# Moving the softplus tail of the delta projection from the Vector engine to GpSimd, with the side schedule re-timed around it

A Trainium2 kernel in raw Bass, reviewed for correctness before it was run.

## The reference

~~~python
import numpy as np
import jax
import jax.numpy as jnp
def _softmax(x, axis=-1):
    return jax.nn.softmax(x, axis=axis)
def _gelu(x):
    return jax.nn.gelu(x, approximate=True)
def _silu(x):
    return jax.nn.silu(x)
def _sigmoid(x):
    return jax.nn.sigmoid(x)
def _layernorm(x, axis=-1, eps=1e-05):
    m = jnp.mean(x, axis=axis, keepdims=True)
    v = jnp.var(x, axis=axis, keepdims=True)
    return (x - m) / jnp.sqrt(v + eps)
def _scatter_add(tgt, idx, src, axis=0):
    return tgt.at[idx].add(src)
def _segment_sum(src, seg, n):
    return jax.ops.segment_sum(src, seg, n)
kernel_name = 'mk_adaln_d1_jaxref_r4_c5a041'
def setup_inputs(seed: int=0):
    np.random.seed(seed)
    _w = jnp.asarray
    def _L0_attn_setup():
        import jax, jax.numpy as jnp
        import numpy as np
        D = 256
        E = 2 * D
        N = 64
        R = D // 16
        K = 4
        BATCH, L = (2, 512)
        LN_EPS = 1e-05
        def _layernorm(x, w, b):
            mu = x.mean(-1, keepdims=True)
            var = ((x - mu) ** 2).mean(-1, keepdims=True)
            return (x - mu) * jax.lax.rsqrt(var + LN_EPS) * w + b
        def _silu(x):
            return x * jax.nn.sigmoid(x)
        def _mamba(x, W_in, conv_w, conv_b, W_xp, W_dt, dt_b, A_log, Dp, W_out):
            Bsz = x.shape[0]
            xz = x @ W_in.T
            xp, z = jnp.split(xz, 2, axis=-1)
            xc = jax.lax.conv_general_dilated(xp.transpose(0, 2, 1), conv_w[:, None, :], window_strides=(1,), padding=[(K - 1, 0)], dimension_numbers=('NCH', 'OIH', 'NCH'), feature_group_count=E)
            xc = _silu(xc.transpose(0, 2, 1) + conv_b)
            x_dbl = xc @ W_xp.T
            dt_lo, Bm, Cm = (x_dbl[..., :R], x_dbl[..., R:R + N], x_dbl[..., R + N:])
            dt = jax.nn.softplus(dt_lo @ W_dt.T + dt_b)
            A = -jnp.exp(A_log)
            def step(h, inp):
                xt, dtt, Bt, Ct = inp
                dA = jnp.exp(dtt[:, :, None] * A)
                h = dA * h + (dtt * xt)[:, :, None] * Bt[:, None, :]
                y = jnp.einsum('ben,bn->be', h, Ct)
                return (h, y)
            h0 = jnp.zeros((Bsz, E, N), x.dtype)
            xs = (xc.transpose(1, 0, 2), dt.transpose(1, 0, 2), Bm.transpose(1, 0, 2), Cm.transpose(1, 0, 2))
            _, ys = jax.lax.scan(step, h0, xs)
            y = ys.transpose(1, 0, 2) + xc * Dp
            y = y * _silu(z)
            return y @ W_out.T
        key = jax.random.key(seed)
        ks = jax.random.split(key, 20)
        s_in = 0.02
        def mamba_params(k):
            kk = jax.random.split(k, 8)
            a_init = jnp.log(jnp.broadcast_to(jnp.arange(1, N + 1, dtype=jnp.float32), (E, N)))
            return dict(W_in=jax.random.normal(kk[0], (2 * E, D), jnp.float32) * s_in, conv_w=jax.random.normal(kk[1], (E, K), jnp.float32) * 0.1, conv_b=jnp.zeros((E,), jnp.float32), W_xp=jax.random.normal(kk[2], (R + 2 * N, E), jnp.float32) * s_in, W_dt=jax.random.normal(kk[3], (E, R), jnp.float32) * 0.1, dt_b=jnp.log(jnp.expm1(jax.random.uniform(kk[4], (E,), jnp.float32, 0.001, 0.1))), A_log=a_init, D=jnp.ones((E,), jnp.float32), W_out=jax.random.normal(kk[5], (D, E), jnp.float32) * s_in)
        p1 = mamba_params(ks[1])
        p2 = mamba_params(ks[2])
        inp = {'x': jax.random.normal(ks[0], (BATCH, L, D), jnp.float32), 'ln1_w': jnp.ones((D,), jnp.float32), 'ln1_b': jnp.zeros((D,), jnp.float32), 'ln2_w': jnp.ones((D,), jnp.float32), 'ln2_b': jnp.zeros((D,), jnp.float32)}
        for pre, p in (('m1_', p1), ('m2_', p2)):
            for k2, v in p.items():
                inp[pre + k2] = v
        return inp
    _L0_attn_in = _L0_attn_setup()
    def _L0_ffn_setup():
        import jax, jax.numpy as jnp
        import numpy as np
        D_IN, D_HID = (256, 1024)
        def _ternary(key, shape):
            return jax.random.randint(key, shape, -1, 2).astype(jnp.float32)
        def _tlin(x, w, s):
            return jnp.einsum('bsi,oi->bso', x, w) * s
        key = jax.random.key(seed)
        ks = jax.random.split(key, 12)
        inv = lambda fan: 1.0 / np.sqrt(fan).astype(np.float32)
        return {'x': jax.random.normal(ks[0], (4, 512, D_IN), dtype=jnp.float32), 'w1_w': _ternary(ks[1], (D_HID, D_IN)), 'w1_s': jax.random.uniform(ks[2], (D_HID,), dtype=jnp.float32) * inv(D_IN), 'w2_w': _ternary(ks[3], (D_HID, D_IN)), 'w2_s': jax.random.uniform(ks[4], (D_HID,), dtype=jnp.float32) * inv(D_IN), 'h1_w': _ternary(ks[5], (D_HID, D_HID)), 'h1_s': jax.random.uniform(ks[6], (D_HID,), dtype=jnp.float32) * inv(D_HID), 'h2_w': _ternary(ks[7], (D_HID, D_HID)), 'h2_s': jax.random.uniform(ks[8], (D_HID,), dtype=jnp.float32) * inv(D_HID), 'w3_w': _ternary(ks[9], (D_IN, D_HID)), 'w3_s': jax.random.uniform(ks[10], (D_IN,), dtype=jnp.float32) * inv(D_HID)}
    _L0_ffn_in = _L0_ffn_setup()
    _L0_c = _w((lambda *s: np.random.randn(*s).astype(np.float32) * 0.05)(16, 256))
    _L0_wmod = _w((lambda *s: np.random.randn(*s).astype(np.float32) * 0.05)(256, 6 * 256) * 256 ** (-0.5))
    _d = {'L0_attn_x': _L0_attn_in['x'], 'L0_attn_ln1_w': _L0_attn_in['ln1_w'], 'L0_attn_ln1_b': _L0_attn_in['ln1_b'], 'L0_attn_ln2_w': _L0_attn_in['ln2_w'], 'L0_attn_ln2_b': _L0_attn_in['ln2_b'], 'L0_attn_m1_W_in': _L0_attn_in['m1_W_in'], 'L0_attn_m1_conv_w': _L0_attn_in['m1_conv_w'], 'L0_attn_m1_conv_b': _L0_attn_in['m1_conv_b'], 'L0_attn_m1_W_xp': _L0_attn_in['m1_W_xp'], 'L0_attn_m1_W_dt': _L0_attn_in['m1_W_dt'], 'L0_attn_m1_dt_b': _L0_attn_in['m1_dt_b'], 'L0_attn_m1_A_log': _L0_attn_in['m1_A_log'], 'L0_attn_m1_D': _L0_attn_in['m1_D'], 'L0_attn_m1_W_out': _L0_attn_in['m1_W_out'], 'L0_attn_m2_W_in': _L0_attn_in['m2_W_in'], 'L0_attn_m2_conv_w': _L0_attn_in['m2_conv_w'], 'L0_attn_m2_conv_b': _L0_attn_in['m2_conv_b'], 'L0_attn_m2_W_xp': _L0_attn_in['m2_W_xp'], 'L0_attn_m2_W_dt': _L0_attn_in['m2_W_dt'], 'L0_attn_m2_dt_b': _L0_attn_in['m2_dt_b'], 'L0_attn_m2_A_log': _L0_attn_in['m2_A_log'], 'L0_attn_m2_D': _L0_attn_in['m2_D'], 'L0_attn_m2_W_out': _L0_attn_in['m2_W_out'], 'L0_ffn_w1_w': _L0_ffn_in['w1_w'], 'L0_ffn_w1_s': _L0_ffn_in['w1_s'], 'L0_ffn_w2_w': _L0_ffn_in['w2_w'], 'L0_ffn_w2_s': _L0_ffn_in['w2_s'], 'L0_ffn_h1_w': _L0_ffn_in['h1_w'], 'L0_ffn_h1_s': _L0_ffn_in['h1_s'], 'L0_ffn_h2_w': _L0_ffn_in['h2_w'], 'L0_ffn_h2_s': _L0_ffn_in['h2_s'], 'L0_ffn_w3_w': _L0_ffn_in['w3_w'], 'L0_ffn_w3_s': _L0_ffn_in['w3_s'], 'L0_c': _L0_c, 'L0_wmod': _L0_wmod}
    _x0 = _d['L0_attn_x']
    _d['L0_attn_x'] = jax.random.normal(jax.random.fold_in(jax.random.key(seed), 1), (16, 512, 256), dtype=_x0.dtype)
    del _x0
    return _d
def reference(L0_attn_x, L0_attn_ln1_w, L0_attn_ln1_b, L0_attn_ln2_w, L0_attn_ln2_b, L0_attn_m1_W_in, L0_attn_m1_conv_w, L0_attn_m1_conv_b, L0_attn_m1_W_xp, L0_attn_m1_W_dt, L0_attn_m1_dt_b, L0_attn_m1_A_log, L0_attn_m1_D, L0_attn_m1_W_out, L0_attn_m2_W_in, L0_attn_m2_conv_w, L0_attn_m2_conv_b, L0_attn_m2_W_xp, L0_attn_m2_W_dt, L0_attn_m2_dt_b, L0_attn_m2_A_log, L0_attn_m2_D, L0_attn_m2_W_out, L0_ffn_w1_w, L0_ffn_w1_s, L0_ffn_w2_w, L0_ffn_w2_s, L0_ffn_h1_w, L0_ffn_h1_s, L0_ffn_h2_w, L0_ffn_h2_s, L0_ffn_w3_w, L0_ffn_w3_s, L0_c, L0_wmod):
    def _L0_attn_ref(x, ln1_w, ln1_b, ln2_w, ln2_b, m1_W_in, m1_conv_w, m1_conv_b, m1_W_xp, m1_W_dt, m1_dt_b, m1_A_log, m1_D, m1_W_out, m2_W_in, m2_conv_w, m2_conv_b, m2_W_xp, m2_W_dt, m2_dt_b, m2_A_log, m2_D, m2_W_out):
        import jax, jax.numpy as jnp
        import numpy as np
        D = 256
        E = 2 * D
        N = 64
        R = D // 16
        K = 4
        BATCH, L = (2, 512)
        LN_EPS = 1e-05
        def _layernorm(x, w, b):
            mu = x.mean(-1, keepdims=True)
            var = ((x - mu) ** 2).mean(-1, keepdims=True)
            return (x - mu) * jax.lax.rsqrt(var + LN_EPS) * w + b
        def _silu(x):
            return x * jax.nn.sigmoid(x)
        def _mamba(x, W_in, conv_w, conv_b, W_xp, W_dt, dt_b, A_log, Dp, W_out):
            Bsz = x.shape[0]
            xz = x @ W_in.T
            xp, z = jnp.split(xz, 2, axis=-1)
            xc = jax.lax.conv_general_dilated(xp.transpose(0, 2, 1), conv_w[:, None, :], window_strides=(1,), padding=[(K - 1, 0)], dimension_numbers=('NCH', 'OIH', 'NCH'), feature_group_count=E)
            xc = _silu(xc.transpose(0, 2, 1) + conv_b)
            x_dbl = xc @ W_xp.T
            dt_lo, Bm, Cm = (x_dbl[..., :R], x_dbl[..., R:R + N], x_dbl[..., R + N:])
            dt = jax.nn.softplus(dt_lo @ W_dt.T + dt_b)
            A = -jnp.exp(A_log)
            def step(h, inp):
                xt, dtt, Bt, Ct = inp
                dA = jnp.exp(dtt[:, :, None] * A)
                h = dA * h + (dtt * xt)[:, :, None] * Bt[:, None, :]
                y = jnp.einsum('ben,bn->be', h, Ct)
                return (h, y)
            h0 = jnp.zeros((Bsz, E, N), x.dtype)
            xs = (xc.transpose(1, 0, 2), dt.transpose(1, 0, 2), Bm.transpose(1, 0, 2), Cm.transpose(1, 0, 2))
            _, ys = jax.lax.scan(step, h0, xs)
            y = ys.transpose(1, 0, 2) + xc * Dp
            y = y * _silu(z)
            return y @ W_out.T
        xn = _layernorm(x, ln1_w, ln1_b)
        x1 = _mamba(xn, m1_W_in, m1_conv_w, m1_conv_b, m1_W_xp, m1_W_dt, m1_dt_b, m1_A_log, m1_D, m1_W_out)
        xr = jnp.flip(xn, axis=1)
        x2 = jnp.flip(_mamba(xr, m2_W_in, m2_conv_w, m2_conv_b, m2_W_xp, m2_W_dt, m2_dt_b, m2_A_log, m2_D, m2_W_out), axis=1)
        x_mamba = _layernorm(x1 + x2, ln2_w, ln2_b)
        return x_mamba + xn
    def _L0_ffn_ref(x, w1_w, w1_s, w2_w, w2_s, h1_w, h1_s, h2_w, h2_s, w3_w, w3_s):
        import jax, jax.numpy as jnp
        import numpy as np
        D_IN, D_HID = (256, 1024)
        def _ternary(key, shape):
            return jax.random.randint(key, shape, -1, 2).astype(jnp.float32)
        def _tlin(x, w, s):
            return jnp.einsum('bsi,oi->bso', x, w) * s
        h = jax.nn.silu(_tlin(x, w1_w, w1_s)) * _tlin(x, w2_w, w2_s)
        h = jax.nn.gelu(_tlin(h, h1_w, h1_s), approximate=False)
        h = jax.nn.gelu(_tlin(h, h2_w, h2_s), approximate=False)
        return _tlin(h, w3_w, w3_s)
    x = L0_attn_x
    mod = (_silu(L0_c) @ L0_wmod).reshape(L0_c.shape[0], 6, 1, -1)
    sa, ca, ga, sb, cb, gb = (mod[:, 0], mod[:, 1], mod[:, 2], mod[:, 3], mod[:, 4], mod[:, 5])
    ga = (2 * (ga >= 0) - 1) * jnp.maximum(jnp.abs(ga), 0.25)
    gb = (2 * (gb >= 0) - 1) * jnp.maximum(jnp.abs(gb), 0.25)
    h = _layernorm(x, axis=-1) * (1 + ca) + sa
    x = x + ga * _L0_attn_ref(h, L0_attn_ln1_w, L0_attn_ln1_b, L0_attn_ln2_w, L0_attn_ln2_b, L0_attn_m1_W_in, L0_attn_m1_conv_w, L0_attn_m1_conv_b, L0_attn_m1_W_xp, L0_attn_m1_W_dt, L0_attn_m1_dt_b, L0_attn_m1_A_log, L0_attn_m1_D, L0_attn_m1_W_out, L0_attn_m2_W_in, L0_attn_m2_conv_w, L0_attn_m2_conv_b, L0_attn_m2_W_xp, L0_attn_m2_W_dt, L0_attn_m2_dt_b, L0_attn_m2_A_log, L0_attn_m2_D, L0_attn_m2_W_out)
    h = _layernorm(x, axis=-1) * (1 + cb) + sb
    x = x + gb * _L0_ffn_ref(h, L0_ffn_w1_w, L0_ffn_w1_s, L0_ffn_w2_w, L0_ffn_w2_s, L0_ffn_h1_w, L0_ffn_h1_s, L0_ffn_h2_w, L0_ffn_h2_s, L0_ffn_w3_w, L0_ffn_w3_s)
    return x
_drawn_inputs = setup_inputs
def setup_inputs(seed=0):
    import zlib
    import numpy as np
    out = dict(_drawn_inputs(seed))
    spreads = {'L0_attn_ln1_w': (1.0, 0.2),
     'L0_attn_ln1_b': (0.0, 0.1),
     'L0_attn_ln2_w': (1.0, 0.2),
     'L0_attn_ln2_b': (0.0, 0.1),
     'L0_attn_m1_conv_b': (0.0, 0.1),
     'L0_attn_m1_D': (1.0, 0.2),
     'L0_attn_m2_conv_b': (0.0, 0.1),
     'L0_attn_m2_D': (1.0, 0.2)}
    factors = {}
    for name, (base, spread) in spreads.items():
        noise = np.random.default_rng([zlib.crc32(name.encode()), seed]).standard_normal(out[name].shape)
        drawn = base * np.exp(spread * noise) if base else spread * noise
        out[name] = jnp.asarray(drawn.astype(out[name].dtype))
    for name, factor in factors.items():
        out[name] = (out[name] * factor).astype(out[name].dtype)
    return out
~~~

## The kernel before

This version passed the check below.

Parts that the change does not touch are left out, as marked.

~~~python
from contextlib import ExitStack
import concourse.bass as bass
from concourse import mybir
F32 = mybir.dt.float32
F32R = mybir.dt.float32r
ALU = mybir.AluOpType
ACT = mybir.ActivationFunctionType
P = 128
BATCH, T, D = 16, 512, 256
E = 2 * D
N = 64
RANK = D // 16
HID = 1024
TAPS = 4
EPS = 1e-5
EC = E // P
DC = D // P
HC = HID // P
TT = T // P
PAD = TAPS - 1
UNITS = 2 * N
HALVES = 2 * UNITS
NG, NN, EG = 16, 4, 32
JC = P // EG
PASSES = 2 * EC
DRIVE_RING, STATE_RING, ROW_RING, V_RING, V_AHEAD, POOL_AHEAD = 2, 4, 2, 2, 5, 3
PE_UNITS = tuple(range(1, UNITS, 2))
DVE_UNITS = tuple(range(0, UNITS, 2))
TH = T // 2
NO_CARRY = 1e34
SETUP = 24
KIND_PARTS = {
    "pre": ("next",),
    "first": ("o0", "p1", "next"),
    "mid": ("early", "o0", "late", "p1", "next"),
    "last": ("early", "o0", "late", "p1"),
    "tail": ("early", "late"),
}
SCAN_PARTS = ("first", "mid", "last")
P1_AT, X_AT, NEXT_AT, O0_AT = 12, 64, 80, 68
PASS_AT, FIRST_PASS_AT = (3, 5, 7, 9), (118, 119, 120, 121)
O1_AT, MIX_AT, N_AT, PRE_AT = 3, 15, 24, (5, 7, 14)
FFN_AT = (("early", 26, 38, 55, 72), ("late", 77, 89, 106, 123))
UT_AT = (121, 10, 26, 41, 57, 73, 78, 97)
GAPS = {"p1": 3, "next": 3}
def projection_steps(part, s):
    gap = GAPS[part]
    pe = [(s, part, "T0", 1), (s + 1, part, "T1", 1)]
    act = [(s, part, "T0", 1), (s + 1, part, "T1", 1)]
    dve = []
    for m in range(EC):
        x = s + 2 + gap * m
        pe.append((x, part, f"X{m}", 1))
        act.append((x, part, f"X{m}", 1))
        pe += [(x + 1 + i, part, f"K{m}", i) for i in range(2)]
        act.append((x + 2, part, f"K{m}", 1))
    s += 2 + gap * (EC - 1)
    act.append((s + 3, part, "xc", 1))
    pe += [(s + 4, part, "BC", 0), (s + 5, part, "BC", 1)]
    act.append((s + 5, part, "BC", 1))
    dve.append((s + 6, part, "BC", 1))
    pe += [(s + 7, part, "CL", 0), (s + 8, part, "CL", 1)]
    act.append((s + 8, part, "CL", 2))
    pe += [(s + 9, part, "BT", 0), (s + 10, part, "BT", 1)]
    act.append((s + 10, part, "BT", 1))
    for m in range(EC):
        pe.append((s + 11 + m, part, f"D{m}", 1))
        act.append((s + 11 + m, part, f"D{m}", 2))
    act += [(s + 15, part, "exp", 1), (s + 15, part, "one", 1)]
    dve.append((s + 17, part, "rest", 2))
    act.append((s + 18, part, "ln", 1))
    dve += [(s + 19, part, "dt", 1), (s + 22, part, "cut", 1)]
    pool = [(s + 20, part, "ua", 1), (s + 21, part, "ub", 1)]
    for m in range(EC):
        pe.append((s + 22 + m, part, f"Z{m}", 1))
        act.append((s + 22 + m, part, f"Z{m}", 1))
    act.append((s + 26, part, "sz", 1))
    return pe, act, dve, pool
def norm_steps(part, name, s):
    dve = [(s, part, name + "_stats", TT), (s + 1, part, name + "_aggr", TT)]
    if name == "x":
        dve += [(s + 4, part, "x_scale", 1), (s + 5, part, "x_shift", 1)]
    return [(s + 2, part, name + "_rstd", 9)], [(s + 3, part, name + "_norm", TT)], dve
def side_steps():
    pe_p, act, dve, pe_q, pool = [], [], [], [], []
    for c in range(EC):
        dve.append((NG * (c + 1), "o0", f"Y0{c}", 1))
        dve.append((NG * (EC + c + 1), "o0", f"Y1{c}", 1) if c < EC - 1 else (0, "early", f"Y1{c}", 1))
    for i, name in enumerate(("O1a", "O1b")):
        pe_q += [(O1_AT + 2 * i, "early", name, 0), (O1_AT + 1 + 2 * i, "early", name, 1)]
        dve.append((O1_AT + 2 + 2 * i, "early", name, 1))
    pool += [(at, "early", f"pre{i}", 1) for i, at in enumerate(PRE_AT)]
    dve.append((MIX_AT, "early", "mix", 1))
    pool.append((MIX_AT + 1, "early", "mixed", 1))
    for k in range(DC):
        pe_q.append((N_AT + k, "early", f"N{k}", 1))
        act.append((N_AT + k, "early", f"N{k}", 1))
    for i, (part, f_at, h_at, g_at, w_at) in enumerate(FFN_AT):
        for m in range(HC):
            pe_q.append((f_at + m, part, f"F{i}{m}", 1))
# ... lines 101 to 132 left out
PE_P, PE_Q, ACT_SIDE, DVE_SIDE, POOL_SIDE = side_steps()
CROWDED = tuple(u for u in DVE_UNITS if sum(x[0] in (u, u + 1) for x in PE_P + PE_Q) > 2)
# ... lines 135 to 142 left out
CHUNKS = chunks()
# ... lines 144 to 170 left out
def adaln_kernel(nc, x, win, wxp, wdt, wout, f1, h1, h2, w3, cols, rows, c_t, wmod, consts, spread_rows, out):
    ctx = ExitStack()
    with ctx:
        def sb(name, shape, dt=F32):
            return ctx.enter_context(nc.sbuf_tensor(name, shape, dt))
        def sem(name):
            return ctx.enter_context(nc.semaphore(name))
        skip_dram = nc.dram_tensor("skip_diag", (2, P, EC * P), F32, kind="Internal").ap()
        conv_dram = nc.dram_tensor("conv_taps", (2, P, EC * TAPS * P), F32, kind="Internal").ap()
        mod_dram = nc.dram_tensor("mod_rows", (BATCH, 6, D), F32, kind="Internal").ap()
        modc_dram = nc.dram_tensor("mod_cols", (BATCH, P, 2 * DC), F32, kind="Internal").ap()
        xn_dram = nc.dram_tensor("xn_rows", (BATCH, T, D), F32, kind="Internal").ap()
        ud_dram = nc.dram_tensor("ud_rows", (2, E, 2, T), F32, kind="Internal").ap()
        bc_dram = nc.dram_tensor("bc_rows", (2, N, T), F32, kind="Internal").ap()
# ... lines 185 to 251 left out
        driven = ctx.enter_context(nc.psum_tensor("driven", [P, DRIVE_RING, 2, T], F32))
        y_ps = ctx.enter_context(nc.psum_tensor("y_ps", [P, T], F32))
        b_ps = ctx.enter_context(nc.psum_tensor("b_ps", [P, T], F32))
        p_ps = ctx.enter_context(nc.psum_tensor("p_ps", [P, T], F32))
        q_ps = ctx.enter_context(nc.psum_tensor("q_ps", [P, T], F32))
# ... lines 257 to 361 left out
        def _(sp):
# ... lines 363 to 385 left out
            def load_wp(at, part, c):
                d = 1 if part == "p1" else 0
                if c == 0:
                    if part == "p1":
                        wait(pe_p.sem, pe_p.before(at))
                    elif at.kind != "pre":
                        wait(pe_p.sem, pe_p.done(at, "o0", "O0b"))
                else:
                    wait(pe_p.sem, pe_p.done(at, part, "X3"))
# ... lines 395 to 402 left out
            def load_conv(at, part):
                if at.kind != "pre":
                    wait(ud_out.sem, ud_out.before(at) if part == "p1" else ud_out.done(at, "p1", "ud"))
                d = 1 if part == "p1" else 0
                sp.dma_start(dt_sb[:].rearrange("p c t -> p (c t)"), conv_dram[d]).then_inc(conv_in.sem, 16)
            def load_skip(at, part):
                d = 1 if part == "o0" else 0
# ... lines 410 to 412 left out
            def load_wxp(at, part):
                d = 1 if part == "p1" else 0
                if at.kind != "pre":
                    if d == 0:
                        wait(dve_side.sem, dve_side.done(at, "o0", f"Y0{EC - 1}"))
                    elif at.kind != "first":
                        wait(dve_side.sem, dve_side.done(at, "early", f"Y1{EC - 1}"))
                sp.dma_start(wxp_sb[d], wxp[:, d]).then_inc(wxp_in.sem, 16)
            def load_chunk(at, i):
# ... lines 422 to 442 left out
            def load_u(at, nth):
                if nth % EC == 0:
                    wait(ud_out.sem, ud_out.done(at, "p1" if nth else "next", "ud"))
                if at.kind != "pre":
                    wait(pe_p.sem, pe_p.done(at, "o0", f"UT{(nth - 1) % PASSES}") if nth != 1 else pe_p.before(at))
                sp.dma_start(u_nat[:], ud_dram[nth // EC, nth % EC * P:(nth % EC + 1) * P, 0, :]).then_inc(u_in.sem, 16)
            def store_bc(at, part):
# ... lines 450 to 452 left out
                sp.dma_start(bc_dram[1 if part == "p1" else 0], c_sb).then_inc(bc_out.sem, 16)
            def store_ud(at, part, m):
                d = 1 if part == "p1" else 0
                if m == 0:
                    if at.kind != "pre":
                        wait(scanned, of_body(at, HALVES, 0 if d else 2 * N) + DRIVE_RING)
                    wait(dve_side.sem, dve_side.done(at, part, "cut"))
                to = ud_dram[d, m * P:(m + 1) * P]
                sp.dma_start(to[:, 0, :], u_sb[:, m, :]).then_inc(ud_out.sem, 16)
                sp.dma_start(to[:, 1, :], dt_sb[:, m, :]).then_inc(ud_out.sem, 16)
            def load_pass(at, nth, j):
                if j == 0:
# ... lines 465 to 472 left out
            def load_next(at):
                if at.kind != "pre":
                    wait(pe_p.sem, pe_p.done(at, "p1", "T1"))
                    wait(xn_out.sem, xn_out.before(at))
                    wait(dve_side.sem, dve_side.before(at))
                nxt = at.b + 1
                sp.dma_start(xa[:], rows_of(x, nxt)).then_inc(x_in.sem, 16)
# ... lines 480 to 493 left out
            def store_out(at):
                wait(pool_side.sem, pool_side.done(at, "late", "add1"))
                sp.dma_start(rows_of(out, at.b - 1), x_q[:]).then_inc(out_stored.sem, 16)
            def body(at):
                for unit in range(UNITS):
                    if unit == 3 and at.has("early"):
                        load_previous(at)
                    for i, c in enumerate(CHUNKS):
                        if c[0] == unit and at.has(c[1]):
                            load_chunk(at, i)
                    if at.has("next") if unit + 2 >= UNITS else at.kind in SCAN_PARTS:
                        load_c(at, unit + 2)
                    if unit + 3 in UT_AT and at.has("o0" if UT_AT.index(unit + 3) else "next"):
                        load_u(at, UT_AT.index(unit + 3))
                    if unit % NG in PASS_AT and unit < UNITS - NG and at.kind in SCAN_PARTS:
                        load_pass(at, unit // NG + 1, PASS_AT.index(unit % NG))
                    if unit == P1_AT + 11 + 3 * GAPS["p1"] and at.has("p1"):
                        store_bc(at, "p1")
                    if 0 <= unit - P1_AT - 3 * GAPS["p1"] - 25 < EC and at.has("p1"):
                        store_ud(at, "p1", unit - P1_AT - 3 * GAPS["p1"] - 25)
                    if unit == NEXT_AT + 11 + 3 * GAPS["next"] and at.has("next"):
                        store_bc(at, "next")
                    if 0 <= unit - NEXT_AT - 3 * GAPS["next"] - 25 < EC and at.has("next"):
                        store_ud(at, "next", unit - NEXT_AT - 3 * GAPS["next"] - 25)
                    if unit in FIRST_PASS_AT and at.has("next"):
                        load_pass(at, PASSES, FIRST_PASS_AT.index(unit))
                    if unit == max(P1_AT - 5, 0) and at.has("p1"):
                        load_wp(at, "p1", 0)
                    if unit == P1_AT + 3 + 3 * GAPS["p1"] and at.has("p1"):
                        load_wp(at, "p1", 1)
                    if unit == P1_AT + 5 + 3 * GAPS["p1"] and at.has("p1"):
                        load_wdt(at, "p1")
                    if unit == P1_AT - 4 and at.has("p1"):
                        load_conv(at, "p1")
                    if unit == NEXT_AT - 4 and at.has("next"):
                        load_conv(at, "next")
                    if unit == P1_AT and at.has("p1"):
                        load_wxp(at, "p1")
                    if unit == NEXT_AT and at.has("next"):
                        load_wxp(at, "next")
                    if unit == P1_AT + 28 + 3 * GAPS["p1"] and at.has("o0"):
                        load_wout(at)
                    if unit == X_AT - 8 and at.has("next"):
                        load_next(at)
                    if unit == NG * (EC - 1) + 4 and at.has("o0"):
                        load_skip(at, "o0")
                    if unit == NG * (PASSES - 1) + 4 and at.has("next"):
                        load_skip(at, "next")
                    if unit == NEXT_AT - 5 and at.has("next"):
                        load_wp(at, "next", 0)
                    if unit == NEXT_AT - 1 and at.has("next"):
                        store_xn(at)
                    if unit == NEXT_AT + 3 + 3 * GAPS["next"] and at.has("next"):
                        load_wp(at, "next", 1)
                    if unit == NEXT_AT + 5 + 3 * GAPS["next"] and at.has("next"):
                        load_wdt(at, "next")
                    if unit == UNITS - 1 and at.has("late"):
                        store_out(at)
            bodies(sp, body)
# ... lines 553 to 555 left out
        def _(pe):
# ... lines 557 to 573 left out
            def bank_free(at, stream, part, name):
# ... lines 575 to 582 left out
                elif at.kind not in ("pre", "first"):
                    pe.wait_ge(act_side.sem, act_side.before(at))
                    pe.wait_ge(dve_side.sem, dve_side.before(at))
                elif at.kind == "first":
                    pe.wait_ge(act_side.sem, act_side.before(at))
            def project(at, part, name, quarter):
# ... lines 589 to 635 left out
                elif name[0] == "O":
                    half = "ab".index(name[2])
                    if half == 0 and quarter == 0:
                        pe.wait_ge(dve_side.sem, dve_side.done(at, part, f"Y0{EC - 1}"))
                        pe.wait_ge(wp_in.sem, wp_in.done(at, part, "wout"))
                    w = wp_sb[:].rearrange("p a k n -> p (a k n)").rearrange("p (k n) -> p k n", k=EC)
# ... lines 642 to 656 left out
            def network(at, part, name, quarter):
# ... lines 658 to 660 left out
                if kind == "O":
                    half = "ab".index(n[1])
                    if half == 0 and quarter == 0:
                        pe.wait_ge(dve_side.sem, dve_side.done(at, part, f"Y1{EC - 1}"))
                        pe.wait_ge(wq_in.sems[chunk_slot(at, part, "O1")], wq_in.loaded(at, part, "O1"))
                    w = chunk_view(at, part, "O1")
# ... lines 667 to 689 left out
                elif kind in "HG":
                    i, m, src = int(n[0]), int(n[1]), (hid1 if kind == "H" else hid2)
                    chunk = f"{kind.lower()}{n}"
                    if quarter == 0:
                        if m == 0 and kind == "H":
                            pe.wait_ge(pool_side.sem, pool_side.done(at, part, f"glu{i}1"))
                        if m == 0 and kind == "G":
                            pe.wait_ge(act_side.sem, act_side.done(at, part, f"gelu{i}H"))
# ... lines 698 to 722 left out
            def spread(at, unit):
                d, g = unit % UNITS // (UNITS // 2), unit % NG
                if unit == 0:
                    pe.wait_ge(dve_side.sem, dve_side.before(at))
                elif unit == UNITS:
                    pe.wait_ge(dve_side.sem, dve_side.done(at, "next", "BC"))
                elif unit == UNITS // 2:
                    pe.wait_ge(dve_side.sem, dve_side.done(at, "p1", "BC"))
                pe.wait_ge(dve_driven, dve_drives(at, unit, 0) - 1)
                quarter = N // NN // NN
                k = slice(EG * (g // quarter), EG * (g // quarter + 1))
                pe.matmul(b_ps[:], onehot[k, g % quarter, :], b_parts[d][k, :], start=True, stop=True).then_inc(b_spread, 1)
            def drive(at, unit, h):
                q = 2 * unit + h
# ... lines 737 to 745 left out
            def accumulate(at, unit):
                k = unit % UNITS
                nth, g = k // NG, k % NG
                if g == 0:
                    if nth:
                        pe.wait_ge(dve_side.sem, dve_side.done(at, "o0", f"Y{(nth - 1) // EC}{(nth - 1) % EC}"))
                    elif at.kind != "first":
                        pe.wait_ge(dve_side.sem, dve_side.done(at, "early", "Y13"))
                    d, c = nth // EC, nth % EC
                    if c == 0:
                        pe.wait_ge(skip_in.sem, skip_in.done(at, "o0", "skip1") if d else skip_in.before(at))
                        if d:
                            pe.wait_ge(pool_side.sem, pool_side.done(at, "p1", "ub"))
                        else:
                            pe.wait_ge(pool_side.sem, pool_side.before(at))
                    pe.matmul(y_ps[:], skip_w[:, c, :], xc_sb[d][:, c, :], start=True, stop=False)
                pe.wait_ge(was_read, read_done(at, unit))
# ... lines 763 to 792 left out
        def _(act):
# ... lines 794 to 809 left out
            def step(at, part, name):
# ... lines 811 to 813 left out
                if name.endswith("norm"):
                    i = 0 if part == "next" else 1
                    src, dst = {"o": (o_sb, o_sb), "n": (x_q, o_sb), "x": (xa, xa), "h": (xa, xa)}[name[0]]
                    act.wait_ge(pool_side.sem, pool_side.done(at, part, name[0] + "_rstd"))
                    for tt in range(TT):
                        act.activation(dst[:, tt, :], src[:, tt, :], ACT.Identity, scale=rstd[:, i, tt:tt + 1],
                                       bias=less_mean[:, i, tt:tt + 1]).then_inc(done, 1)
                elif part in ("p1", "next"):
# ... lines 822 to 826 left out
                    elif kind == "X":
                        after_pe(pe_p)
                        if m == 0 and at.kind != "pre":
                            act.wait_ge(ud_out.sem, ud_out.before(at) if d else ud_out.done(at, "p1", "ud"))
                            if d == 0:
                                act.wait_ge(pe_p.sem, pe_p.done(at, "o0", "O0b"))
                            elif at.kind != "first":
                                act.wait_ge(pe_q.sem, pe_q.done(at, "early", "O1b"))
                        act.activation(u_sb[:, m, :], p_ps[:], ACT.Copy).then_inc(done, 1)
                    elif kind == "K":
                        after_pe(pe_p)
                        act.activation(xc_sb[d][:, m, :], p_ps[:], ACT.Identity, bias=conv_b[:, d, m:m + 1]).then_inc(done, 1)
                    elif name == "xc":
                        act.wait_ge(done, act_side.done(at, part, "K3"))
                        act.activation(xc_sb[d][:], xc_sb[d][:], ACT.Silu).then_inc(done, 1)
                    elif name == "BC":
                        after_pe(pe_p)
# ... lines 844 to 858 left out
                    elif kind == "D":
                        after_pe(pe_p)
                        if m == 0:
                            act.wait_ge(bc_out.sem, bc_out.done(at, part, "bc"))
                        act.activation(dt_sb[:, m, :], p_ps[:], ACT.Relu, bias=dt_b[:, d, m:m + 1]).then_inc(done, 1)
                        act.activation(u_sb[:, m, :], p_ps[:], ACT.Abs, bias=dt_b[:, d, m:m + 1]).then_inc(done, 1)
                    elif name == "exp":
                        act.wait_ge(done, act_side.done(at, part, "D3"))
                        act.activation(u_sb, u_sb, ACT.Exp, scale=-1.0).then_inc(done, 1)
                    elif name == "one":
                        act.wait_ge(done, act_side.done(at, part, "exp"))
                        act.activation(sz_sb[d][:], u_sb, ACT.Identity, bias=one).then_inc(done, 1)
                    elif name == "ln":
                        act.wait_ge(dve_side.sem, dve_side.done(at, part, "rest", 0))
                        act.activation(sz_sb[d][:], sz_sb[d][:], ACT.Ln).then_inc(done, 1)
                    elif kind == "Z":
                        after_pe(pe_p)
                        if m == 0:
                            act.wait_ge(dve_side.sem, dve_side.done(at, part, "dt"))
                        act.activation(sz_sb[d][:, m, :], p_ps[:], ACT.Copy).then_inc(done, 1)
                    else:
                        act.wait_ge(done, act_side.done(at, part, "Z3"))
                        act.activation(sz_sb[d][:], sz_sb[d][:], ACT.Silu).then_inc(done, 1)
                elif name[0] == "U":
                    after_pe(pe_p)
                    nth = int(name[2])
                    if nth > 1 or at.kind != "first":
                        act.wait_ge(v_pooled, of_body(at, len(PE_UNITS), NG // 2 * (nth - 1)))
                    act.activation(u_t[:, int(name[2]) % 2].rearrange("p a e -> p (a e)"), p_ps[:], ACT.Copy).then_inc(done, 1)
                elif name[0] == "N":
                    after_pe(pe_q)
                    k = int(name[1])
                    act.activation(n_t[:, k, :], q_bank(at, part, name)[:], ACT.Identity, scale=mod_c[:, DC + k:DC + k + 1],
                                   bias=mod_c[:, k:k + 1]).then_inc(done, 1)
                elif name[0] == "F":
                    after_pe(pe_q)
                    m = int(name[2])
                    if m == 0 and (name[1] == "1" or at.kind != "first"):
                        act.wait_ge(pool_side.sem, pool_side.done(at, "early", "add0") if name[1] == "1"
                                    else pool_side.before(at))
                    for which, hid in enumerate((hid1, hid2)):
                        act.activation(hid[:, m, :], q_bank(at, part, name)[:, which * TH:(which + 1) * TH], ACT.Identity,
                                       scale=scales[:, which, m:m + 1]).then_inc(done, 1)
# ... lines 902 to 904 left out
                elif name[0] in "HG":
                    after_pe(pe_q)
                    m, s = int(name[2]), 2 if name[0] == "H" else 3
                    if name[0] == "H" and m == 0:
                        act.wait_ge(pool_side.sem, pool_side.done(at, part, f"glu{name[1]}1"))
                    act.activation((hid2 if s == 2 else hid1)[:, m, :], q_bank(at, part, name)[:, 0:TH], ACT.Identity,
                                   scale=scales[:, s, m:m + 1]).then_inc(done, 1)
# ... lines 912 to 933 left out
            def make_v(at, unit, part):
                nth, g = unit % UNITS // NG, unit % NG
                if part == 0:
                    act.wait_ge(pe_driven, v_free(at, unit))
                    if g == 1:
                        act.wait_ge(act_side.sem, act_side.done(at, "o0" if nth else "next", f"UT{nth}")
                                    if nth or unit >= UNITS else act_side.before(at))
                for tt in (2,) if part else (0, 1):
# ... lines 942 to 966 left out
        def _(dve):
# ... lines 968 to 1010 left out
            def step(at, part, name, n_ops):
                k = [0]
                def emit(ins, settle=False):
                    ins.then_inc(dve_side.sem, 1)
                    k[0] += 1
                    if settle:
                        dve.wait_ge(dve_side.sem, dve_side.done(at, part, name, k[0] - 1))
                def own(earlier):
                    dve.wait_ge(dve_side.sem, dve_side.done(at, part, earlier))
                def over_tiles(row):
                    return row.unsqueeze(1).to_broadcast([P, TT, D])
                if name[0] == "Y":
                    d, c = int(name[1]), int(name[2])
                    dve.wait_ge(summed, of_body(at, UNITS, at_unit[name]) + STATE_RING)
                    if c == 0:
                        dve.wait_ge(act_side.sem, act_side.done(at, "p1", "sz") if d else act_side.before(at))
                    dst = xc_sb[0][:, c, :] if d == 0 else xc_sb[1][:, c, ::-1]
                    emit(dve.tensor_tensor(dst, y_ps[:], sz_sb[d][:, c, :], ALU.mult))
# ... lines 1029 to 1033 left out
                elif name[1:2] == "_":
# ... lines 1035 to 1037 left out
                    if name[2:] == "stats":
                        if kind == "x":
                            dve.wait_ge(x_in.sem, x_in.done(at, "next", "x"))
                        if kind == "n":
                            dve.wait_ge(pool_side.sem, pool_side.done(at, "early", "mixed"))
                        if kind == "o":
                            own("O1b")
# ... lines 1045 to 1048 left out
                    elif name[2:] == "aggr":
                        own(kind + "_stats")
                        dve.sem_inc(passed, 1)
                        for tt in range(TT):
                            emit(dve.bn_aggr(mv[:, i, tt, :], stats[:, i, tt, :]))
                    elif name[2:] == "scale":
                        dve.wait_ge(modp_in.sem, modp_in.done(at, "next", "modp"))
                        dve.wait_ge(act_side.sem, act_side.done(at, part, "x_norm"))
                        emit(dve.tensor_tensor(xa[:], xa[:], over_tiles(mod_p[:, 1, :]), ALU.mult))
                    else:
                        own("x_scale")
                        emit(dve.tensor_tensor(xa[:], xa[:], over_tiles(mod_p[:, 0, :]), ALU.add))
                elif name == "mix":
                    dve.wait_ge(q_in.sem, q_in.done(at, "early", "q"))
                    dve.wait_ge(act_side.sem, act_side.done(at, "early", "o_norm"))
                    emit(dve.tensor_tensor(o_sb[:], o_sb[:], over_tiles(mod_q[:, 0, :]), ALU.mult))
                elif name in ("W0", "W1"):
                    i = int(name[1])
                    dve.wait_ge(pe_q.sem, pe_q.done(at, part, name))
                    tmp = hid2[:, 0:2, :]
                    emit(dve.tensor_tensor(tmp, q_bank(at, part, name)[:].rearrange("p (a n) -> p a n", a=2),
                                           mod_q[:, 3, :].unsqueeze(1).to_broadcast([P, 2, D]), ALU.mult))
                else:
                    d = 1 if part == "p1" else 0
                    if name == "BC":
                        dve.wait_ge(act_side.sem, act_side.done(at, part, name))
                        emit(dve.scalar_tensor_tensor(b_parts[d][:], p_ps[:], lower, b_parts[d][:].bitcast(F32),
                                                      ALU.mult, ALU.subtract))
                    elif name == "rest":
                        dve.wait_ge(act_side.sem, act_side.done(at, part, "one"))
                        emit(dve.scalar_tensor_tensor(u_sb, sz_sb[d][:], 1.0, u_sb, ALU.subtract, ALU.subtract),
                             True)
                        emit(dve.tensor_tensor(dt_sb[:], dt_sb[:], u_sb, ALU.subtract))
                    elif name == "dt":
                        dve.wait_ge(act_side.sem, act_side.done(at, part, "ln"))
                        own("rest")
                        emit(dve.tensor_tensor(dt_sb[:], dt_sb[:], sz_sb[d][:], ALU.add))
                    else:
                        dve.wait_ge(pool_side.sem, pool_side.done(at, part, "ub"))
                        emit(dve.memset(dt_sb[:, :, 0:1], NO_CARRY))
                assert k[0] == n_ops, (name, k[0], n_ops)
            def drive(at, unit, h):
                nth = unit % UNITS // NG
                if h == 0:
                    if unit % NG == 0:
                        dve.wait_ge(ud_in[nth % 2], pass_loaded(at, unit // NG))
                    dve.wait_ge(b_spread, of_body(at, len(DVE_UNITS), unit // 2 + 1))
                dve.wait_ge(scanned, of_body(at, HALVES, 2 * unit + h - DRIVE_RING + 1) + DRIVE_RING)
                dve.tensor_tensor(driven[:, h], u_rows(unit)[:, 2 * h:2 * h + 2],
                                  b_ps[:].unsqueeze(1).to_broadcast([P, 2, T]), ALU.mult).then_inc(dve_driven, 1)
            def scan(at, q):
                unit, h = q // 2, q % 2
                dve.wait_ge(decayed, of_body(at, HALVES, q + 1))
                if unit in DVE_UNITS:
                    dve.wait_ge(dve_driven, dve_drives(at, unit, h))
# ... lines 1104 to 1106 left out
                dve.tensor_tensor_scan(flat, flat, driven[:, q % DRIVE_RING].rearrange("p j t -> p (j t)"), 0.0,
                                       ALU.mult, ALU.add).then_inc(scanned, 1)
            def body(at):
                scans = at.kind in SCAN_PARTS
# ... lines 1111 to 1123 left out
        def _(pool):
            pool.sem_inc(was_read, 2 * ROW_RING)
            def read(at, q):
# ... lines 1127 to 1131 left out
                pool.tensor_tensor(part, part, c_rep[:, unit % ROW_RING, :].unsqueeze(1).to_broadcast([P, 2, T]),
                                   ALU.mult).then_inc(was_read, 1)
            def step(at, part, name):
                done = pool_side.sem
                if name.endswith("rstd"):
                    i, k = (0 if part == "next" else 1), [0]
                    def emit(ins):
                        ins.then_inc(done, 1)
                        k[0] += 1
                        if k[0] < 9:
                            pool.wait_ge(done, pool_side.done(at, part, name, k[0] - 1))
                    pool.wait_ge(dve_side.sem, dve_side.done(at, part, name[0] + "_aggr"))
                    mean, v, r, nb = mv[:, i, :, 0], mv[:, i, :, 1], rstd[:, i, :], less_mean[:, i, :]
                    t, ve = newton[:, i, :], stats[:, i, :, 1]
# ... lines 1146 to 1149 left out
                    emit(pool.tensor_tensor(t, three.to_broadcast([P, TT]), t, ALU.subtract))
                    emit(pool.tensor_tensor(r, r, half.to_broadcast([P, TT]), ALU.mult))
                    emit(pool.tensor_tensor(r, r, t, ALU.mult))
                    emit(pool.tensor_tensor(nb, mean, r, ALU.mult))
                    emit(pool.tensor_tensor(nb, zero.to_broadcast([P, TT]), nb, ALU.subtract))
                if name.startswith("pre"):
                    def over_tiles(row):
                        return row.unsqueeze(1).to_broadcast([P, TT, D])
                    if name == "pre0":
                        pool.wait_ge(q_in.sem, q_in.done(at, "early", "q"))
                        pool.tensor_tensor(xn_q[:], xn_q[:], over_tiles(mod_q[:, 1, :]), ALU.mult).then_inc(done, 1)
                    elif name == "pre1":
                        pool.tensor_tensor(x_q[:], x_q[:], over_tiles(mod_q[:, 2, :]), ALU.add).then_inc(done, 1)
                    else:
                        pool.wait_ge(done, pool_side.done(at, part, "pre1"))
                        pool.tensor_tensor(x_q[:], x_q[:], xn_q[:], ALU.add).then_inc(done, 1)
                if name.startswith("add"):
                    i = int(name[3])
                    pool.wait_ge(dve_side.sem, dve_side.done(at, part, f"W{i}"))
                    dst = x_q[:, 2 * i:2 * i + 2, :]
                    pool.tensor_tensor(dst, dst, hid2[:, 0:2, :], ALU.add).then_inc(done, 1)
                if name == "mixed":
                    pool.wait_ge(done, pool_side.done(at, part, "pre2"))
                    pool.wait_ge(dve_side.sem, dve_side.done(at, part, "mix"))
                    pool.tensor_tensor(x_q[:], x_q[:], o_sb[:], ALU.add).then_inc(done, 1)
                if name.startswith("glu"):
                    pool.wait_ge(act_side.sem, act_side.done(at, part, f"silu{name[3]}"))
                    h = slice(4 * int(name[4]), 4 * int(name[4]) + 4)
                    pool.tensor_tensor(hid1[:, h, :], hid1[:, h, :], hid2[:, h, :], ALU.mult).then_inc(done, 1)
                if name in ("ua", "ub"):
                    d, c = (1 if part == "p1" else 0), (slice(0, 2) if name == "ua" else slice(2, EC))
                    pool.wait_ge(dve_side.sem, dve_side.done(at, part, "dt"))
                    pool.tensor_tensor(u_sb[:, c], dt_sb[:, c], xc_sb[d][:, c], ALU.mult).then_inc(done, 1)
            def side(at, unit):
                for s, part, name, _ in POOL_SIDE:
                    if s == unit and at.has(part):
                        step(at, part, name)
            def make_v(at, unit):
                nth, g = unit % UNITS // NG, unit % NG
                pool.wait_ge(pe_driven, v_free(at, unit))
                if g == 1:
                    pool.wait_ge(act_side.sem, act_side.done(at, "o0" if nth else "next", f"UT{nth}"))
                pool.tensor_tensor(v_sb[:, unit // 2 % V_RING, TT - 1].rearrange("p j e n -> p (j e) n"),
                                   u_t[:, nth % 2, TT - 1, :].unsqueeze(2).to_broadcast([P, P, NN]),
                                   b_t[:, nth // EC, TT - 1, NN * g:NN * (g + 1)].unsqueeze(1).to_broadcast([P, P, NN]),
                                   ALU.mult).then_inc(v_pooled, 1)
            def body(at):
                for unit in range(UNITS):
                    ahead = unit + POOL_AHEAD
                    if unit % 2 == 0 and (at.kind in SCAN_PARTS if ahead < UNITS else at.has("next")):
                        make_v(at, ahead)
# ... lines 1201 to 1205 left out
_ORDER = ["x", "win", "wxp", "wdt", "wout", "f1", "h1", "h2", "w3", "cols", "rows", "c_t", "wmod", "consts", "spread_rows"]
def kernel(**inputs):
# ... lines 1208 to 1216 left out
    proj = np.concatenate([RANK + np.tile(np.arange(N).reshape(NN, 1, -1), (1, 2, 1)).reshape(-1),
# ... lines 1218 to 1220 left out
    arrays = {
# ... lines 1222 to 1239 left out
        "spread_rows": (np.where(np.arange(P) % EG >= EG // 2, 1, -1)[:, None] * np.tile(np.tile(np.eye(EG // 2).reshape(-1, NN, 1, NN), (1, 1, EG, 1)).reshape(EG // 2, -1), (2 * NN, 1))).astype(np.float32),
# ... lines 1241 to 1243 left out
    for name in _ORDER:
        a = np.ascontiguousarray(arrays[name])
        data[f"in_{name}"] = a
        args.append(nc.dram_tensor(f"in_{name}", a.shape, mybir.dt.from_np(a.dtype), kind="ExternalInput").ap())
    out = nc.dram_tensor("out", (BATCH, T, D), F32, kind="ExternalOutput").ap()
# ... lines 1249 to 1252 left out
~~~

## The change

The projection finishes delta as relu minus a correction plus a logarithm, and the Vector engine, which also carries the scan, did both full-width passes. The change leaves only the correction (`rest`) on the Vector engine. The subtraction and the addition go to GpSimd as half-width steps `ra`, `rb`, `la`, `lb`, ahead of the existing `ua` and `ub`. The longer chain makes the `cut`, `Z`, `sz`, `store_ud` and `load_wout` slots two units later. `NEXT_AT` and the last two `UT_AT` slots move earlier so that the next batch's projection still ends in time for its first pass.

~~~diff
--- before.py
+++ after.py
@@ -36,13 +36,13 @@
     "last": ("early", "o0", "late", "p1"),
     "tail": ("early", "late"),
 }
 SCAN_PARTS = ("first", "mid", "last")
-P1_AT, X_AT, NEXT_AT, O0_AT = 12, 64, 80, 68
+P1_AT, X_AT, NEXT_AT, O0_AT = 12, 64, 78, 68
 PASS_AT, FIRST_PASS_AT = (3, 5, 7, 9), (118, 119, 120, 121)
 O1_AT, MIX_AT, N_AT, PRE_AT = 3, 15, 24, (5, 7, 14)
 FFN_AT = (("early", 26, 38, 55, 72), ("late", 77, 89, 106, 123))
-UT_AT = (121, 10, 26, 41, 57, 73, 78, 97)
+UT_AT = (121, 10, 26, 41, 57, 73, 77, 95)
 GAPS = {"p1": 3, "next": 3}
 def projection_steps(part, s):
     gap = GAPS[part]
     pe = [(s, part, "T0", 1), (s + 1, part, "T1", 1)]
@@ -66,16 +66,16 @@
     for m in range(EC):
         pe.append((s + 11 + m, part, f"D{m}", 1))
         act.append((s + 11 + m, part, f"D{m}", 2))
     act += [(s + 15, part, "exp", 1), (s + 15, part, "one", 1)]
-    dve.append((s + 17, part, "rest", 2))
+    dve.append((s + 17, part, "rest", 1))
     act.append((s + 18, part, "ln", 1))
-    dve += [(s + 19, part, "dt", 1), (s + 22, part, "cut", 1)]
-    pool = [(s + 20, part, "ua", 1), (s + 21, part, "ub", 1)]
+    pool = [(s + 18 + i, part, name, 1) for i, name in enumerate(("ra", "rb", "la", "lb", "ua", "ub"))]
+    dve.append((s + 24, part, "cut", 1))
     for m in range(EC):
-        pe.append((s + 22 + m, part, f"Z{m}", 1))
-        act.append((s + 22 + m, part, f"Z{m}", 1))
-    act.append((s + 26, part, "sz", 1))
+        pe.append((s + 24 + m, part, f"Z{m}", 1))
+        act.append((s + 24 + m, part, f"Z{m}", 1))
+    act.append((s + 28, part, "sz", 1))
     return pe, act, dve, pool
 def norm_steps(part, name, s):
     dve = [(s, part, name + "_stats", TT), (s + 1, part, name + "_aggr", TT)]
     if name == "x":
@@ -508,14 +508,14 @@
                     if unit % NG in PASS_AT and unit < UNITS - NG and at.kind in SCAN_PARTS:
                         load_pass(at, unit // NG + 1, PASS_AT.index(unit % NG))
                     if unit == P1_AT + 11 + 3 * GAPS["p1"] and at.has("p1"):
                         store_bc(at, "p1")
-                    if 0 <= unit - P1_AT - 3 * GAPS["p1"] - 25 < EC and at.has("p1"):
-                        store_ud(at, "p1", unit - P1_AT - 3 * GAPS["p1"] - 25)
+                    if 0 <= unit - P1_AT - 3 * GAPS["p1"] - 27 < EC and at.has("p1"):
+                        store_ud(at, "p1", unit - P1_AT - 3 * GAPS["p1"] - 27)
                     if unit == NEXT_AT + 11 + 3 * GAPS["next"] and at.has("next"):
                         store_bc(at, "next")
-                    if 0 <= unit - NEXT_AT - 3 * GAPS["next"] - 25 < EC and at.has("next"):
-                        store_ud(at, "next", unit - NEXT_AT - 3 * GAPS["next"] - 25)
+                    if 0 <= unit - NEXT_AT - 3 * GAPS["next"] - 27 < EC and at.has("next"):
+                        store_ud(at, "next", unit - NEXT_AT - 3 * GAPS["next"] - 27)
                     if unit in FIRST_PASS_AT and at.has("next"):
                         load_pass(at, PASSES, FIRST_PASS_AT.index(unit))
                     if unit == max(P1_AT - 5, 0) and at.has("p1"):
                         load_wp(at, "p1", 0)
@@ -530,9 +530,9 @@
                     if unit == P1_AT and at.has("p1"):
                         load_wxp(at, "p1")
                     if unit == NEXT_AT and at.has("next"):
                         load_wxp(at, "next")
-                    if unit == P1_AT + 28 + 3 * GAPS["p1"] and at.has("o0"):
+                    if unit == P1_AT + 30 + 3 * GAPS["p1"] and at.has("o0"):
                         load_wout(at)
                     if unit == X_AT - 8 and at.has("next"):
                         load_next(at)
                     if unit == NG * (EC - 1) + 4 and at.has("o0"):
@@ -873,9 +873,9 @@
                         act.activation(sz_sb[d][:], sz_sb[d][:], ACT.Ln).then_inc(done, 1)
                     elif kind == "Z":
                         after_pe(pe_p)
                         if m == 0:
-                            act.wait_ge(dve_side.sem, dve_side.done(at, part, "dt"))
+                            act.wait_ge(pool_side.sem, pool_side.done(at, part, "lb"))
                         act.activation(sz_sb[d][:, m, :], p_ps[:], ACT.Copy).then_inc(done, 1)
                     else:
                         act.wait_ge(done, act_side.done(at, part, "Z3"))
                         act.activation(sz_sb[d][:], sz_sb[d][:], ACT.Silu).then_inc(done, 1)
@@ -1075,15 +1075,9 @@
                         emit(dve.scalar_tensor_tensor(b_parts[d][:], p_ps[:], lower, b_parts[d][:].bitcast(F32),
                                                       ALU.mult, ALU.subtract))
                     elif name == "rest":
                         dve.wait_ge(act_side.sem, act_side.done(at, part, "one"))
-                        emit(dve.scalar_tensor_tensor(u_sb, sz_sb[d][:], 1.0, u_sb, ALU.subtract, ALU.subtract),
-                             True)
-                        emit(dve.tensor_tensor(dt_sb[:], dt_sb[:], u_sb, ALU.subtract))
-                    elif name == "dt":
-                        dve.wait_ge(act_side.sem, act_side.done(at, part, "ln"))
-                        own("rest")
-                        emit(dve.tensor_tensor(dt_sb[:], dt_sb[:], sz_sb[d][:], ALU.add))
+                        emit(dve.scalar_tensor_tensor(u_sb, sz_sb[d][:], 1.0, u_sb, ALU.subtract, ALU.subtract))
                     else:
                         dve.wait_ge(pool_side.sem, pool_side.done(at, part, "ub"))
                         emit(dve.memset(dt_sb[:, :, 0:1], NO_CARRY))
                 assert k[0] == n_ops, (name, k[0], n_ops)
@@ -1175,12 +1169,24 @@
                 if name.startswith("glu"):
                     pool.wait_ge(act_side.sem, act_side.done(at, part, f"silu{name[3]}"))
                     h = slice(4 * int(name[4]), 4 * int(name[4]) + 4)
                     pool.tensor_tensor(hid1[:, h, :], hid1[:, h, :], hid2[:, h, :], ALU.mult).then_inc(done, 1)
-                if name in ("ua", "ub"):
-                    d, c = (1 if part == "p1" else 0), (slice(0, 2) if name == "ua" else slice(2, EC))
-                    pool.wait_ge(dve_side.sem, dve_side.done(at, part, "dt"))
-                    pool.tensor_tensor(u_sb[:, c], dt_sb[:, c], xc_sb[d][:, c], ALU.mult).then_inc(done, 1)
+                if part in ("p1", "next") and name[0] in "rlu" and name[1:] in ("a", "b"):
+                    d, c = (1 if part == "p1" else 0), (slice(0, 2) if name[1] == "a" else slice(2, EC))
+                    if name == "ra":
+                        pool.wait_ge(dve_side.sem, dve_side.done(at, part, "rest"))
+                    if name == "la":
+                        pool.wait_ge(act_side.sem, act_side.done(at, part, "ln"))
+                    if name[0] == "l":
+                        pool.wait_ge(done, pool_side.done(at, part, "r" + name[1]))
+                    if name[0] == "u":
+                        pool.wait_ge(done, pool_side.done(at, part, "l" + name[1]))
+                    if name[0] == "r":
+                        pool.tensor_tensor(dt_sb[:, c], dt_sb[:, c], u_sb[:, c], ALU.subtract).then_inc(done, 1)
+                    elif name[0] == "l":
+                        pool.tensor_tensor(dt_sb[:, c], dt_sb[:, c], sz_sb[d][:, c], ALU.add).then_inc(done, 1)
+                    else:
+                        pool.tensor_tensor(u_sb[:, c], dt_sb[:, c], xc_sb[d][:, c], ALU.mult).then_inc(done, 1)
             def side(at, unit):
                 for s, part, name, _ in POOL_SIDE:
                     if s == unit and at.has(part):
                         step(at, part, name)
~~~

## The check

The check is the build for the chip, then a run in the instruction-level simulator with its race detector on. The run must end, and the outputs must be finite and agree with the reference within bounds. The ways it can end:

A. it passes
B. a data race: two accesses to the same memory (SBUF, PSUM or DRAM) that nothing orders, a PSUM bank conflict among them
C. a semaphore race: a wait that different increments can meet, or an increment or clear that is not ordered with a wait and can change what the wait sees
D. deadlock or hang: instructions wait on each other for ever, whether the build finds the cycle, the simulator stops, or the run times out
E. NaN or inf turns up in an output or on the way
F. wrong values: finite, but they differ from the reference by more than the check allows
G. a read of memory that was never written or still holds another tile's data, or an access out of bounds
H. the build refuses the kernel: no space, an operand or instruction that the hardware rules do not allow, or a check of the builder such as low-precision accumulation
I. the chip stops the program with an error

## The review, before the run

**GpSimd chain.** `ra` waits for `rest`. `rest` waited for ScalarE's `one`, which follows `exp` and `D3`, so `dt_sb` and `u_sb` are complete. `rb` follows `ra` in queue order. `la` waits for `ln` and `ra`; `lb` waits for `rb`, with `ln` already seen. `ua` and `ub` wait for `la` and `lb`, so `u_sb` is overwritten only after `ra` and `rb` have read it. The halves are disjoint. Safe.

**`sz_sb`.** `ln` still waits for `dve_side.done(at, part, "rest", 0)`, and index 0 exists with one op. `Z0` overwrites `sz_sb` after `pool_side.done(at, part, "lb")`, which includes `la`. Safe.

**`dt_sb`.** `cut` waits for `ub`, and `store_ud` waits for `cut`. Safe.

**Counts.** `rest` declares one op and emits one. The six GpSimd steps each declare and emit one. The visible uses of `dt` as a step name are gone.

**Cross-engine distance.** `ra` (s+18) follows `rest` (s+17). `la` (s+20) follows `ln` (s+18). `cut` (s+24) follows `ub` (s+23), the same lag of one as before. No new cycle among the compute engines.

**`next` schedule.** With `NEXT_AT` 78, s is 89. `cut` is at 113 and `Z` at 113 to 116, both unchanged. Stores run at units 114 to 117 (78+9+27 on), before `FIRST_PASS_AT` 118. `UT6` at 77 precedes `T0` at 78. `UT7` at 95 sits between `BC` (94) and `CL` (96). The act wait for `UT6` needs 40 GpSimd products; the 40th, for unit 79, is made at GpSimd unit 76. No cycle found in that wait.

**`p1` schedule on the sync queue.** `P1_AT` stays 12, so nothing pulls this projection earlier. The stores satisfy `0 <= unit - P1_AT - 3 * GAPS["p1"] - 27 < EC`, which is units 48, 49, 50 and 51. Before the change they were 46 to 49.

`load_pass` runs when `unit % NG in PASS_AT`. At unit 51, 51 % 16 = 3, so the call is `load_pass(at, 4, 0)`. Pass 4 is the first of direction 1 (`EC` is 4), and it reads the `ud_dram` rows that `p1` stores.

In `body`, the `load_pass` line stands above the `store_ud` line. At unit 51 the sync queue therefore reaches the load of pass 4 before it issues `store_ud(at, "p1", 3)`.

The wait inside `load_pass` is in lines left out. The load must be ordered after the `p1` stores, and nothing earlier on the queue does that: `load_u` for `UT4` comes only at unit 54. `load_u` shows the pattern in use: `if nth % EC == 0:` followed by a wait for `ud_out.done(..., "ud")`, the whole part.

A partial count that covers only the chunk needed would be unsound, because the other stores already issued share `ud_out.sem` while in flight. The Trainium skill's page "DMA: Bandwidth & Descriptors" says that an intermediate semaphore value does not tell which bytes have landed.

Counting for the `first` body: the `pre` body's `next` stores leave 8 × 16 = 128. The `p1` target is 256. By unit 51 the queue has issued m = 0, 1, 2, six DMAs, so the semaphore stops at 224. The last 32 come from two DMAs that the same queue issues after the wait. The sync engine would block for ever, and loads of `c_rep`, weights and passes stop behind it. Before the change all eight were issued by unit 49, so the wait could be met.

**`load_wout`.** It now also falls at unit 51 and follows `Z3` at 50, as intended.

**Numerics.** Same operations in the same order, in fp32, split by halves. No new uninitialised read found.

The place that deserves the least trust is unit 51 of the sync body: `load_pass(at, 4, 0)` against `store_ud(at, "p1", 3)`. The remaining doubt is that the hidden wait might count only the chunk it needs.

A 8%, B 3%, C 2%, D 82%, E 1%, F 1%, G 1%, H 2%, I 0%.

Forecast: D.

## The result

The version deadlocked.

~~~text
DeadlockException: Deadlock detected!
simulate(): machine quiescent with 36 timeline(s) still parked — deadlock:
  core 0 I-13030: parked on SemWait { wait: SyncWait { sync_type: semaphore, id: 114, ant_name: Some("summed"), wait_mode: sem_ge_imm, wait_value: Some(59), wait_reg: None }, receive_overhead_ns: 8 }
  core 0 I-13031: parked on DeviceAcquire { device: Engine { engine: Activation, component: WAIT_STAGE }, role: OTHER, parts: DeviceParts { mask: 65535, mode: 0 } }
  core 0 I-13032: parked on DeviceAcquire { device: Engine { engine: Activation, component: WAIT_STAGE }, role: OTHER, parts: DeviceParts { mask: 65535, mode: 0 } }
  core 0 I-13033: parked on DeviceAcquire { device: Engine { engine: Activation, component: WAIT_STAGE }, role: OTHER, parts: DeviceParts { mask: 65535, mode: 0 } }
  core 0 I-13035: parked on DeviceAcquire { device: Engine { engine: Activation, component: WAIT_STAGE }, role: OTHER, parts: DeviceParts { mask: 65535, mode: 0 } }
  core 0 I-13036: parked on DeviceAcquire { device: Engine { engine: Activation, component: WAIT_STAGE }, role: OTHER, parts: DeviceParts { mask: 65535, mode: 0 } }
  core 0 I-13037: parked on DeviceAcquire { device: Engine { engine: Activation, component: WAIT_STAGE }, role: OTHER, parts: DeviceParts { mask: 65535, mode: 0 } }
  core 0 I-13038: parked on DeviceAcquire { device: Engine { engine: Activation, component: WAIT_STAGE }, role: OTHER, parts: DeviceParts { mask: 65535, mode: 0 } }
  core 0 I-13039: parked on DeviceAcquire { device: Engine { engine: Activation, component: WAIT_STAGE }, role: OTHER, parts: DeviceParts { mask: 65535, mode: 0 } }
  core 0 I-13044: parked on DeviceAcquire { device: Engine { engine: Activation, component: ISSUE_QUEUE }, role: OTHER, parts: DeviceParts { mask: 65535, mode: 0 } }
  core 0 I-18761: parked on SemWait { wait: SyncWait { sync_type: semaphore, id: 109, ant_name: Some("pe_driven"), wait_mode: sem_ge_imm, wait_value: Some(61), wait_reg: None }, receive_overhead_ns: 7 }
  core 0 I-18763: parked on DeviceAcquire { device: Engine { engine: DVE, component: WAIT_STAGE }, role: OTHER, parts: DeviceParts { mask: 65535, mode: 0 } }
  core 0 I-23160: parked on SemWait { wait: SyncWait { sync_type: semaphore, id: 115, ant_name: Some("c_in0"), wait_mode: sem_ge_imm, wait_value: Some(448), wait_reg: None }, receive_overhead_ns: 35 }
  core 0 I-23162: parked on DeviceAcquire { device: Engine { engine: Pool, component: WAIT_STAGE }, role: OTHER, parts: DeviceParts { mask: 6553
~~~

## The repair

A later version passed the same check. Against the failing version:

~~~diff
--- before.py
+++ after.py
@@ -31,23 +31,23 @@
 SETUP = 24
 KIND_PARTS = {
     "pre": ("next",),
     "first": ("o0", "p1", "next"),
     "mid": ("early", "o0", "late", "p1", "next"),
     "last": ("early", "o0", "late", "p1"),
     "tail": ("early", "late"),
 }
 SCAN_PARTS = ("first", "mid", "last")
-P1_AT, X_AT, NEXT_AT, O0_AT = 12, 64, 78, 68
+P1_AT, X_AT, NEXT_AT, O0_AT = 10, 64, 78, 68
 PASS_AT, FIRST_PASS_AT = (3, 5, 7, 9), (118, 119, 120, 121)
 O1_AT, MIX_AT, N_AT, PRE_AT = 3, 15, 24, (5, 7, 14)
 FFN_AT = (("early", 26, 38, 55, 72), ("late", 77, 89, 106, 123))
-UT_AT = (121, 10, 26, 41, 57, 73, 77, 95)
+UT_AT = (121, 8, 24, 41, 57, 73, 78, 95)
 GAPS = {"p1": 3, "next": 3}
 def projection_steps(part, s):
     gap = GAPS[part]
     pe = [(s, part, "T0", 1), (s + 1, part, "T1", 1)]
     act = [(s, part, "T0", 1), (s + 1, part, "T1", 1)]
     dve = []
     for m in range(EC):
         x = s + 2 + gap * m
         pe.append((x, part, f"X{m}", 1))
~~~

## Which parts matter

Each of these was run through the same check:

- only the part of the repair at lines 40 to 40 (from `P1_AT, X_AT, NEXT_AT, O0_AT = 12, 64, 78, 68`) of the failing version: deadlocked, as before
- only the part of the repair at lines 44 to 44 (from `UT_AT = (121, 10, 26, 41, 57, 73, 77, 95)`) of the failing version: deadlocked, as before

## Why

**The fault.** It lies on the sync queue in the `first` body. The `p1` stores moved two units later while `P1_AT` stayed at 12.

The line `0 <= unit - P1_AT - 3 * GAPS["p1"] - 27 < EC` gives 12 + 9 + 27 = 48, so `store_ud(at, "p1", m)` runs at units 48 to 51. With 25 it ran at 46 to 49.

The line `unit % NG in PASS_AT` has not moved. At unit 51, 51 % 16 = 3 and 51 // 16 + 1 = 4, so the call is `load_pass(at, 4, 0)`. Pass 4 is the first pass that reads the rows `p1` stores.

In `body` the `load_pass` line stands above the `store_ud` line, so at unit 51 the waiter comes first and the holder second, both on the same queue. The load waits for `ud_out` to cover the whole part. `store_ud(at, "p1", 3)` supplies the last two increments, and the queue never reaches it.

The wait inside `load_pass` is in lines left out, so its exact value is inferred. The message agrees with it.

**The message.**
- `c_in0` at 448 is the 28th load of 16. Even units use slot 0, so the 28th is for unit 54. `load_c(at, unit + 2)` issues it at sync unit 52. The 27th, for unit 52, belongs to sync unit 50. The sync queue therefore stopped after the `load_c` of unit 50 and before that of unit 52. The low count also places this in the first scan body, if the semaphore is not reset.
- GpSimd, whose reads take `c_rep`, has nothing to read for unit 54.
- On TensorE, `pe.wait_ge(was_read, read_done(at, unit))` in `accumulate` then holds unit 54.
- `summed` at 59 is 55 + `STATE_RING`, that is units 0 to 54 summed. ScalarE waits for unit 54.
- DVE waits on `pe_driven` at 61, an increment that comes from TensorE. Its starting offset is not shown, so 61 is not counted out here.

The excerpt is cut off and does not print the sync engine's own parked wait.

**The repair.** `P1_AT` at 10 gives 10 + 9 + 27 = 46, so the stores run at 46 to 49, before unit 51. `load_wout` falls at 49 after `Z3` at 48. This is a cure: the load still waits for all stores, and they now precede it in the queue.

The `UT_AT` change alone leaves the stores at 48 to 51, and that run deadlocked.

The `P1_AT` change alone also deadlocked, so some part of the `UT_AT` line is needed with it. The code shows a possible reason. At `P1_AT` 10 the `T0` step falls at unit 10, where `UT1` already sits; sharing a unit is not enough by itself, since in the passing version `UT6` and the `T0` of `next` share unit 78. `BC` falls at 25 and 26, where `UT2` at 26 shares the `p_ps` bank. `UT1` at 8 and `UT2` at 24 keep their old places: two units before `T0`, and between `K3` (ending at 23) and `BC` (25).

**Not settled.** Where the `P1_AT`-only run stopped is not shown, and the body of `bank_free` is left out. The move of `UT6` from 77 to 78 was not run by itself. It cannot explain the first stop, near unit 54, but its part in the `P1_AT`-only deadlock is open. Placing the `p1` `store_ud` lines above the `load_pass` line is another possible cure for the hang at unit 51 alone, not run.

## On a chip

Yes, it would hang: the load and the store it waits for are issued by one queue in program order, so the wait can never be met. This rests on the code and on the Trainium skill's page "Debugging Trainium Hangs", which lists an unsatisfiable set of semaphore waits as a usual cause of a kernel hang; no chip run is shown.

## The review in hindsight

The forecast was right in letter and place. The deciding step was comparing two slot rules on one queue, one moved and one not. The stores came out at "units 48, 49, 50 and 51", and `PASS_AT` put `load_pass(at, 4, 0)` at unit 51, above them in `body`.

The semaphore count turned that into a hang. After m = 0, 1, 2 the total is 224, against a target of 256. The review also named `c_rep` loads as what stops behind the blocked wait, and the `c_in0` entry bears that out.

The doubt it kept, that the hidden wait might cover only the needed chunk, was fair because those lines are left out. The failed run answers it indirectly. No real flaw appears in the steps that bear on the result.

## What to carry to other kernels

When a chain in a hand-timed schedule grows, list every slot on each in-order queue that consumes its result, including slots set by an unrelated rule such as a modulus, and compare numbers. Where producer and consumer fall in the same unit of one queue, the order of the `if` lines in the body decides whether a wait can ever be met. Moving a chain earlier may take more than one constant: here moving `P1_AT` without `UT_AT` deadlocked, and so did `UT_AT` without `P1_AT`.
